# A change to a kernel

A Trainium2 kernel in raw Bass. Each change is traced through the code before it is run; then its result is given, and at the end why.

## The inputs

From the reference program:

~~~python
kernel_name = 'mk_sandwich_d1_jaxref_r8_2f93e9'
_drawn_inputs = setup_inputs
def setup_inputs(seed: int=0):
    np.random.seed(seed)
    _w = jnp.asarray
    def _L0_attn_setup():
        import math
        import jax, jax.numpy as jnp
        import numpy as np
        N_HEAD = 16
        key = jax.random.key(seed)
        k1, k2, k3, k4 = jax.random.split(key, 4)
        B, T, C, R = (4, 256, 128, 64)
        std = 0.02
        return {'hidden_states': jax.random.normal(k1, (B, T, C), dtype=jnp.float32), 'W_basis': jax.random.normal(k2, (R, C), dtype=jnp.float32) * std, 'W_v': jax.random.normal(k3, (C, C), dtype=jnp.float32) * std, 'b_v': jnp.zeros((C,), dtype=jnp.float32), 'W_o': jax.random.normal(k4, (C, C), dtype=jnp.float32) * std, 'b_o': jnp.zeros((C,), dtype=jnp.float32)}
    _L0_attn_in = _L0_attn_setup()
    def _L0_ffn_setup():
        import jax, jax.numpy as jnp
        import numpy as np
        D_IN, D_HID = (128, 512)
        def _ternary(key, shape):
            return jax.random.randint(key, shape, -1, 2).astype(jnp.float32)
        def _tlin(x, w, s):
            return jnp.einsum('bsi,oi->bso', x, w) * s
        key = jax.random.key(seed)
        ks = jax.random.split(key, 12)
        inv = lambda fan: 1.0 / np.sqrt(fan).astype(np.float32)
        return {'x': jax.random.normal(ks[0], (4, 256, D_IN), dtype=jnp.float32), 'w1_w': _ternary(ks[1], (D_HID, D_IN)), 'w1_s': jax.random.uniform(ks[2], (D_HID,), dtype=jnp.float32) * inv(D_IN), 'w2_w': _ternary(ks[3], (D_HID, D_IN)), 'w2_s': jax.random.uniform(ks[4], (D_HID,), dtype=jnp.float32) * inv(D_IN), 'h1_w': _ternary(ks[5], (D_HID, D_HID)), 'h1_s': jax.random.uniform(ks[6], (D_HID,), dtype=jnp.float32) * inv(D_HID), 'h2_w': _ternary(ks[7], (D_HID, D_HID)), 'h2_s': jax.random.uniform(ks[8], (D_HID,), dtype=jnp.float32) * inv(D_HID), 'w3_w': _ternary(ks[9], (D_IN, D_HID)), 'w3_s': jax.random.uniform(ks[10], (D_IN,), dtype=jnp.float32) * inv(D_HID)}
    _L0_ffn_in = _L0_ffn_setup()
    _d = {'L0_attn_hidden_states': _L0_attn_in['hidden_states'], 'L0_attn_W_basis': _L0_attn_in['W_basis'], 'L0_attn_W_v': _L0_attn_in['W_v'], 'L0_attn_b_v': _L0_attn_in['b_v'], 'L0_attn_W_o': _L0_attn_in['W_o'], 'L0_attn_b_o': _L0_attn_in['b_o'], 'L0_ffn_w1_w': _L0_ffn_in['w1_w'], 'L0_ffn_w1_s': _L0_ffn_in['w1_s'], 'L0_ffn_w2_w': _L0_ffn_in['w2_w'], 'L0_ffn_w2_s': _L0_ffn_in['w2_s'], 'L0_ffn_h1_w': _L0_ffn_in['h1_w'], 'L0_ffn_h1_s': _L0_ffn_in['h1_s'], 'L0_ffn_h2_w': _L0_ffn_in['h2_w'], 'L0_ffn_h2_s': _L0_ffn_in['h2_s'], 'L0_ffn_w3_w': _L0_ffn_in['w3_w'], 'L0_ffn_w3_s': _L0_ffn_in['w3_s']}
    _x0 = _d['L0_attn_hidden_states']
    _d['L0_attn_hidden_states'] = jax.random.normal(jax.random.fold_in(jax.random.key(seed), 1), (8, 1024, 128), dtype=_x0.dtype)
    del _x0
    return _d
def setup_inputs(seed=0):
    import zlib
    import numpy as np
    out = dict(_drawn_inputs(seed))
    spreads = {'L0_attn_b_v': (0.0, 0.1), 'L0_attn_b_o': (0.0, 0.1)}
    factors = {}
    for name, (base, spread) in spreads.items():
        noise = np.random.default_rng([zlib.crc32(name.encode()), seed]).standard_normal(out[name].shape)
        drawn = base * np.exp(spread * noise) if base else spread * noise
        out[name] = jnp.asarray(drawn.astype(out[name].dtype))
    for name, factor in factors.items():
        out[name] = (out[name] * factor).astype(out[name].dtype)
    return out
~~~

## The kernel

This version passes the check below. Parts that the changes do not touch are left out, as marked.

~~~python
from contextlib import ExitStack
import concourse.bass as bass
from concourse import mybir
F32 = mybir.dt.float32
F32R = mybir.dt.float32r
BF16 = mybir.dt.bfloat16
I32 = mybir.dt.int32
U32 = mybir.dt.uint32
ALU = mybir.AluOpType
ACT = mybir.ActivationFunctionType
AX_X = mybir.AxisListType.X
P = 128
BANK = 512
EPS = 1e-5
NEG = -3.0e38
def layer_kernel(nc, x, w_basis_dup_t, w_v, w_o_t, b_v, b_o, w_mlp_t, s_mlp, s_down, out):
    T = x.shape[1]
    B = x.shape[0]
    C = x.shape[2]
    R = w_basis_dup_t.shape[1] // 2
    HID = w_mlp_t.shape[1]
    KC = HID // P
    NT = T // P
    HALVES = T // BANK
    G = B * T // BANK
    GT = BANK // P
    SCALE = float(R) ** -0.5
    assert C == P and 2 * R == P and HALVES == 2 and B % 2 == 0
    half_tiles = [range(NT // 2), range(NT // 2, NT)]
# ... lines 30 to 36 left out
    NMX = len(max_chunks)
    W1, W2, WH1, WH2, W3 = 0, 1, 2, 2 + KC, 2 + 2 * KC
    WK = W3 + 1
    W_STEP = 3
    w_late = range(W_STEP * (B // 2 - 1), WK)
    assert w_mlp_t.shape[0] == WK * P and KC * C == HID
    with ExitStack() as ctx:
        def sb(name, shape, dt=F32, scope=ctx):
            return scope.enter_context(nc.sbuf_tensor(name, shape, dt))
        def sem(name):
            return ctx.enter_context(nc.semaphore(name))
        x_sb = sb("x_sb", [P, B * NT, C])
# ... lines 49 to 52 left out
        ident = sb("ident", [P, P])
# ... lines 54 to 60 left out
        ln_mean = sb("ln_mean", [P, NT])
        ln_var = sb("ln_var", [P, NT])
        ln_rstd = sb("ln_rstd", [P, NT])
# ... lines 64 to 72 left out
        o_sb = [sb(f"o_sb{p}", [P, NT, C + 1]) for p in range(2)]
        o_ln = sb("o_ln", [P, NT, C])
        xn2 = sb("xn2", [P, GT, C])
        xt_hi = sb("xt_hi", [P, 1, BANK], F32R)
        xt_lo = sb("xt_lo", [P, 1, BANK], F32R)
        with ExitStack() as one:
            w_raw = sb("w_raw", [P, WK, HID], F32, one)
            w_basis = sb("w_basis", [P, P], F32, one)
# ... lines 81 to 86 left out
            b_vo_bc = sb("b_vo_bc", [P, P], F32, one)
            xn = sb("xn", [P, NT, C], F32, one)
            xt = sb("xt", [P, T], F32, one)
            lat_hh = [sb(f"lat_hh{p}", [P, T], F32R, one) for p in range(2)]
            lat_hl = [sb(f"lat_hl{p}", [P, T], F32R, one) for p in range(2)]
            lat_l1 = [sb(f"lat_l1{p}", [R + 1, T], F32R, one) for p in range(2)]
            lat_hm = [sb(f"lat_hm{p}", [R + 1, T], F32R, one) for p in range(2)]
            values = [sb(f"values{p}", [P, NT, C + 1], F32, one) for p in range(2)]
            probs = sb("probs", [P, probs_cols], F32, one)
            row_max = sb("row_max", [P, 2, NT], F32, one)
        with ExitStack() as two:
# ... lines 98 to 108 left out
            y_ln = sb("y_ln", [P, GT, C], F32, two)
        with ExitStack() as one:
            ps = lambda name, shape: one.enter_context(nc.psum_tensor(name, shape, F32))
            ps_prep = ps("ps_prep", [P, 2, BANK])
            ps_max = ps("ps_max", [P, 2, BANK])
            ps_s = ps("ps_s", [P, 2, BANK])
            ps_o = ps("ps_o", [P, 2, BANK])
        with ExitStack() as two:
            ps = lambda name, shape: two.enter_context(nc.psum_tensor(name, shape, F32))
            ps_t = ps("ps_t", [P, GT, P])
            ps_y = ps("ps_y", [P, GT, P])
# ... lines 120 to 129 left out
        setup_dve = sem("setup_dve")
        pool_step = sem("pool_step")
        w_hi_ready = sem("w_hi_ready")
        w_lo_ready = sem("w_lo_ready")
        flag_step = sem("flag_step")
        ln1_step = sem("ln1_step")
        ln1_var = sem("ln1_var")
# ... lines 137 to 142 stand in the diff
        hi_ready = sem("hi_ready")
        hm_ready = sem("hm_ready")
        lo_ready = sem("lo_ready")
        val_done = sem("val_done")
        val_ready = sem("val_ready")
        max_scores_done = sem("max_scores_done")
        max_ready = sem("max_ready")
        max_joined = sem("max_joined")
        max_row_done = sem("max_row_done")
        max_row_ready = sem("max_row_ready")
# ... lines 153 to 158 left out
        post_ready = sem("post_ready")
# ... lines 160 to 163 left out
        both_ready = sem("both_ready")
# ... lines 165 to 194 left out
        def aggregate(v, steps, stats, mean, var, d, eps):
            n = C // 2
            v.tensor_tensor(mean, stats[:, :, 1], stats[:, :, 4], ALU.add)
            steps.then(v.tensor_tensor(d, stats[:, :, 1], stats[:, :, 4], ALU.subtract))
            v.tensor_scalar(mean, mean, 0.5, None, ALU.mult)
            v.scalar_tensor_tensor(out=var, in0=stats[:, :, 2], scalar=2 * n * eps,
                                   in1=stats[:, :, 5], op0=ALU.add, op1=ALU.add)
            steps.then(v.scalar_tensor_tensor(out=d, in0=d, scalar=0.25, in1=d, op0=ALU.mult, op1=ALU.mult))
            return v.scalar_tensor_tensor(out=var, in0=var, scalar=0.5 / n, in1=d,
                                          op0=ALU.mult, op1=ALU.add)
        AGGREGATE_STEPS = 2
        x_cols, y_cols = slice(0, GT), slice(GT, 2 * GT)
# ... lines 207 to 211 left out
        def _(sp):
            xr = x.rearrange("b (t p) c -> b p t c", p=P)
            def load_x(b, b_dram):
                sp.dma_start(x_sb[:, bass.ts(b, NT), :], xr[b_dram]).then_inc(x_loaded, 16)
            load_x(0, 0)
            for dst, src in ((w_basis[:], w_basis_dup_t), (w_v_sb[:], w_v), (w_o_sb[:], w_o_t),
                             (b_v_col[:], b_v), (b_o_bc[:], b_o.to_broadcast([P, C]))):
                sp.dma_start(dst, src).then_inc(w_attn_loaded, 16)
            for b in range(1, B):
# ... lines 221 to 226 left out
            outr = out.rearrange("b (h t p) c -> (b h) p t c", p=P, t=GT)
            with sp.Fori(0, G) as g:
                sp.wait_ge(out_ready, g + 1)
                sp.dma_start(outr[bass.ds(g, 1)].rearrange("g p t c -> (g p) t c"),
                             x_sb[:, bass.ts(g, GT), :]).then_inc(out_stored, 16)
            sp.wait_ge(out_stored, 16 * G)
        @block.gpsimd
        def _(pool):
            st = Steps(pool, pool_step, 0)
            st.then(pool.memset(ident[:], 0.0))
            st.then(pool.affine_select(out=ident[:], in_=ident[:], compare_op=ALU.not_equal, fill=1.0,
                                       base=0, pattern=[[-1, P]], channel_multiplier=1))
            st.then(pool.tensor_copy(ident_bf[:], ident[:]))
# ... lines 240 to 246 left out
            for p in range(2):
                st.then(pool.memset(values[p][:, :, C:C + 1], 1.0))
                st.then(pool.memset(lat_l1[p][R:R + 1, :].bitcast(F32), 1.0))
            pool.memset(minus_half[:], -0.5).then_inc(consts_ready, 1)
            def copy_hm(b, p):
                for h in range(HALVES):
                    s = slice(h * BANK, (h + 1) * BANK)
                    pool.wait_ge(hi_ready, HALVES * b + h + 1)
                    pool.tensor_tensor(lat_hm[p][0:R, s], lat_hh[p][0:R, s].bitcast(F32),
                                       ones[0:R, 0:1].to_broadcast([R, BANK]),
                                       ALU.mult).then_inc(hm_ready, 1)
            def rstd1(b):
                pool.wait_ge(ln1_var, b + 1)
                pool.tensor_tensor(ln_rstd[:], ln_var[:], minus_half[:], ALU.pow).then_inc(ln1_rstd, 1)
            def rstd_post(b):
                pool.wait_ge(post_var, b + 1)
                pool.tensor_tensor(post_rstd[:], post_v[:], minus_half[:], ALU.pow).then_inc(post_ready, 1)
            def add_x1(b):
                pool.wait_ge(o_ln_ready, b + 1)
                xs = x_sb[:, bass.ts(b, NT), :]
                pool.tensor_tensor(xs, xs, o_ln[:], ALU.add).then_inc(x1_ready, 1)
            def rstd_both(n, cols=slice(None)):
                pool.wait_ge(both_var, n + 1)
                pool.tensor_tensor(ln_rstd[:, cols], ln_var[:, cols], minus_half[:, cols],
                                   ALU.pow).then_inc(both_ready, 1)
            def lo_weights(k):
                pool.wait_ge(w_hi_ready, k + 1)
                w = bass.ds(k, 1)
                pool.tensor_tensor(w_lo[:, w], w_raw[:, w], w_hi[:, w].bitcast(F32),
                                   ALU.subtract).then_inc(w_lo_ready, 1)
            pool.wait_ge(consts_ready, 1)
# ... lines 278 to 290 stand in the diff
                if not first:
                    add_x1(b - 1)
            step(0, 0, [0, 1], first=True)
            step(1, 1, [2])
# ... lines 295 to 301 stand in the diff
                pool.wait_ge(y_ln_ready, g + 1)
                xs = x_sb[:, bass.ts(g, GT), :]
                pool.tensor_tensor(xs, xs, y_ln[:], ALU.add).then_inc(out_ready, 1)
            rstd_both(1, x_cols)
            rstd_post(B - 1)
            add_x1(B - 1)
            rstd_both(2, x_cols)
            with pool.Fori(2, G - 2) as g:
                rstd_both(g + 1)
                add_y(g - 2)
            for g in range(G - 2, G + 2):
                rstd_both(g + 1, y_cols)
# ... lines 314 to 334 stand in the diff
                        act.wait_ge(scores_done, NCH * b + n + 1)
                        at = probs_at[j] + q - j * P
                        act.activation(probs[:, at:at + width], ps_s[:, n % 2, 0:width], ACT.Exp,
                                       scale=SCALE).then_inc(probs_ready, 1)
# ... lines 339 to 348 stand in the diff
                w = bass.ds(k, 1)
                act.copy(w_hi[:, w], w_raw[:, w]).then_inc(w_hi_ready, 1)
# ... lines 351 to 369 stand in the diff
                exp(b, 4)
                copy_o(b, p, 3)
                exp(b, 5)
                if norm:
                    normalise(b + 2, 0)
                copy_o(b, p, 4)
                exp(b, 6)
                if norm:
                    normalise(b + 2, 1)
                if prep:
                    copy_o(b, p, 5)
# ... lines 381 to 396 stand in the diff
            step(B - 1, 1, prep=False, norm=False)
            def silu(g, c):
                act.wait_ge(g_done, KC * g + c + 1)
                act.activation(gate[:, c % 2, :], ps_g[:, c % 2, :], ACT.Silu,
                               scale=scales[:, 0, c:c + 1]).then_inc(gate_ready, 1)
            def hi_h1(g, c):
                act.wait_ge(gated, KC * g + c + 1)
                act.copy(h1_hi[:, c, :], h1_full[:, c, :]).then_inc(h1_hi_ready, 1)
# ... lines 405 to 410 left out
            def hi_h2(g, c):
                act.wait_ge(h2_act, KC * g + c + 1)
                act.copy(h2_hi[:, c, :], h2_full[:, c % 2, :]).then_inc(h2_hi_ready, 1)
# ... lines 414 to 419 left out
            def hi_h3(g, c):
                act.wait_ge(h3_act, KC * g + c + 1)
                act.copy(h3_hi[:, c, :], h3_full[:, c % 2, :]).then_inc(h3_hi_ready, 1)
# ... lines 423 to 426 left out
            def mlp_step(g, has_t=True, has_3=True, has_y=True, last_o=False):
                silu(g, 0)
                silu(g, 1)
                if last_o:
                    copy_o(B - 1, 1, NT - 3)
# ... lines 432 to 440 left out
                if last_o:
                    copy_o(B - 1, 1, NT - 2)
# ... lines 443 to 445 left out
                if last_o:
                    copy_o(B - 1, 1, NT - 1)
# ... lines 448 to 450 left out
                if has_t:
                    round_xt(g + 1)
# ... lines 453 to 464 left out
            with act.Fori(2, G - 1) as g:
# ... lines 466 to 474 left out
        def _(v):
            def setup():
                v.wait_ge(w_attn_loaded, 80)
                v.tensor_copy(b_v_bc[:], b_v_col[:].to_broadcast([P, P])).then_inc(setup_dve, 1)
                v.wait_ge(setup_pe, 1)
                v.tensor_copy(w_vo[:], ps_prep[:, 0, 0:P]).then_inc(setup_dve, 1)
                v.wait_ge(setup_pe, 2)
                v.tensor_tensor(b_vo_bc[:], ps_prep[:, 1, 0:P], b_o_bc[:], ALU.add).then_inc(setup_dve, 1)
            def ln1_stats(b, half):
                if half == 0:
                    v.wait_ge(x_loaded, 16 * (b + 1))
                for t in half_tiles[half]:
                    ins = v.bn_stats(bn[:, t, :], x_sb[:, bass.ds(b * NT + t, 1), :])
                ins.then_inc(ln1_step, 1)
            def ln1_variance(b):
                v.wait_ge(ln1_step, LN1_STEPS * b + 2)
                aggregate(v, Steps(v, ln1_step, LN1_STEPS * b + 2), bn[:], ln_mean[:], ln_var[:],
                          ln_t[:], EPS).then_inc(ln1_var, 1)
            def ln1_scale(b):
                v.wait_ge(ln1_rstd, b + 1)
                v.scalar_tensor_tensor(out=ln_bias[:], in0=ln_mean[:], scalar=-1.0, in1=ln_rstd[:],
                                       op0=ALU.mult, op1=ALU.mult).then_inc(ln1_ready, 1)
            def lo_lat(b, p):
                for h in range(HALVES):
                    s = slice(h * BANK, (h + 1) * BANK)
                    v.wait_ge(hi_ready, HALVES * b + h + 1)
                    v.tensor_copy(lat_hl[p][0:R, s], lat_hh[p][0:R, s])
                    v.tensor_tensor(lat_hl[p][R:P, s], ps_prep[R:P, h, :],
# ... lines 503 to 516 stand in the diff
                v.reduce_max(row_max[:, k // BANK, t:t + 1], ps_max[:, n % 2, 0:width],
                             AX_X).then_inc(max_ready, 1)
            def join_max(b):
                v.wait_ge(max_ready, NMX * (b + 1))
                two = slice(BANK // P, NT)
                v.tensor_tensor(row_max[:, 0, two], row_max[:, 0, two], row_max[:, 1, two],
                                ALU.max).then_inc(max_joined, 1)
            def post_stats(b, p, tiles):
                for t in tiles:
                    v.wait_ge(o_ready, NT * b + t + 1)
                    ins = v.bn_stats(post_bn[:, t, :], o_sb[p][:, t, 0:C])
                return ins
            def post_variance(b, p, ins):
                st = Steps(v, post_step, POST_STEPS * b)
                st.then(ins)
                r = o_sb[p][:, :, C]
                v.scalar_tensor_tensor(out=post_r2[:], in0=r, scalar=EPS, in1=r,
                                       op0=ALU.mult, op1=ALU.mult)
                st.then(aggregate(v, st, post_bn[:], post_mean[:], post_v[:], post_t[:], 0.0))
                v.tensor_tensor(post_v[:], post_v[:], post_r2[:], ALU.add).then_inc(post_var, 1)
            def post_normalise(b, p, tiles):
                for t in tiles:
                    ins = v.tensor_scalar(o_ln[:, t, :], o_sb[p][:, t, 0:C], post_mean[:, t:t + 1],
                                          post_rstd[:, t:t + 1], ALU.subtract, ALU.mult)
# ... lines 541 to 557 stand in the diff
                if not first:
# ... lines 559 to 581 stand in the diff
                return ins
            def both_variance(n, ins, cols=slice(None)):
                st = Steps(v, both_step, BOTH_STEPS * n)
                st.then(ins)
                aggregate(v, st, bn[:, cols], ln_mean[:, cols], ln_var[:, cols], ln_t[:, cols],
                          EPS).then_inc(both_var, 1)
            def normalise_x1(g, first=0):
                for t in range(GT):
                    a = first + t
                    ins = v.tensor_scalar(xn2[:, t, :], x_sb[:, bass.ds(g * GT + t, 1), :],
                                          ln_mean[:, a:a + 1], ln_rstd[:, a:a + 1],
                                          ALU.subtract, ALU.mult)
                ins.then_inc(xn2_ready, 1)
            def lo_xt(g):
                v.wait_ge(xt2_hi_ready, g + 1)
                v.tensor_tensor(xt_lo[:, 0, :], ps_t[:].rearrange("p t c -> p (t c)"),
                                xt_hi[:, 0, :].bitcast(F32), ALU.subtract).then_inc(xt2_ready, 1)
            def gate_h1(g, c):
                v.wait_ge(gate_ready, KC * g + c + 1)
                v.wait_ge(u_done, KC * g + c + 1)
                v.scalar_tensor_tensor(out=h1_full[:, c, :], in0=ps_u[:, c % 2, :],
                                       scalar=scales[:, 1, c:c + 1], in1=gate[:, c % 2, :],
                                       op0=ALU.mult, op1=ALU.mult).then_inc(gated, 1)
            def lo_h1(g, c):
                v.wait_ge(h1_hi_ready, KC * g + c + 1)
                v.tensor_tensor(h1_lo[:, c, :], h1_full[:, c, :], h1_hi[:, c, :].bitcast(F32),
                                ALU.subtract).then_inc(h1_ready, 1)
            def lo_h2(g, c):
                v.wait_ge(h2_hi_ready, KC * g + c + 1)
                v.tensor_tensor(h2_lo[:, c, :], h2_full[:, c % 2, :], h2_hi[:, c, :].bitcast(F32),
                                ALU.subtract).then_inc(h2_ready, 1)
            def lo_h3(g, c):
                v.wait_ge(h3_hi_ready, KC * g + c + 1)
                v.tensor_tensor(h3_lo[:, c, :], h3_full[:, c % 2, :], h3_hi[:, c, :].bitcast(F32),
                                ALU.subtract).then_inc(h3_ready, 1)
            def y_stats(g):
                v.wait_ge(y_back, g + 1)
                for t in range(GT):
                    ins = v.bn_stats(bn[:, GT + t, :], ps_y[:, t, :])
                return ins
            def normalise_y(g, first=False):
                if not first:
                    v.wait_ge(out_ready, g)
                for t in range(GT):
                    a = GT + t
                    ins = v.tensor_scalar(y_ln[:, t, :], ps_y[:, t, :], ln_mean[:, a:a + 1],
                                          ln_rstd[:, a:a + 1], ALU.subtract, ALU.mult)
                ins.then_inc(y_ln_ready, 1)
            def mlp_step(g, has_x=True, has_t=True, has_3=True, has_y=True, first_y=False,
# ... lines 631 to 639 left out
                if has_3 and has_x:
                    if wait_x1:
                        v.wait_ge(x1_ready, B)
                    ins = x1_stats(g + 2, 0)
# ... lines 644 to 646 left out
                if not has_3:
                    lo_h1(g, 3)
                    ins = x1_stats(g + 2, 0)
                cols = slice(None) if has_x and has_y else x_cols if has_x else y_cols
                both_variance(g + 1, ins, cols)
# ... lines 652 to 656 left out
                if last_post:
                    post_variance(B - 1, 1, post_stats(B - 1, 1, range(NT)))
                if has_3:
                    lo_h3(g - 1, 1)
                v.wait_ge(both_ready, g + 2)
# ... lines 662 to 665 left out
                if has_x:
                    normalise_x1(g + 2)
                if has_3:
                    lo_h3(g - 1, 3)
                for c in range(KC - 1):
                    lo_h2(g, c)
                    if last_post and c < 2:
# ... lines 673 to 693 stand in the diff
            with v.Fori(1, B // 2 - 1) as i:
# ... lines 695 to 710 stand in the diff
            mlp_step(2, first_y=True, wait_x1=True)
            with v.Fori(3, G - 2) as g:
                mlp_step(g)
            mlp_step(G - 2, has_x=False)
            mlp_step(G - 1, has_x=False, has_t=False)
            lo_h2(G - 1, KC - 1)
            both_variance(G + 1, y_stats(G - 2), y_cols)
            lo_h3(G - 1, 0)
            lo_h3(G - 1, 1)
            v.wait_ge(both_ready, G + 2)
# ... lines 721 to 723 left out
            both_variance(G + 2, y_stats(G - 1), y_cols)
            v.wait_ge(both_ready, G + 3)
            normalise_y(G - 1)
        @block.tensor
        def _(pe):
            pe.wait_ge(consts_ready, 1)
            pe.wait_ge(w_attn_loaded, 80)
            pe.matmul(ps_prep[:, 0, 0:P], w_v_sb[:], w_o_sb[:], start=True, stop=True).then_inc(setup_pe, 1)
# ... lines 732 to 760 stand in the diff
                    pe.wait_ge(lo_ready, HALVES * (b + 1))
                if n >= 2:
                    pe.wait_ge(max_ready, NMX * b + n - 1)
                end = (t + 1) * P
                own = k + width == end
                ins = pe.matmul(ps_max[:, n % 2, 0:width], lat_hh[p][:, t * P:end],
                                lat_hl[p][:, k:k + width], start=True, stop=not own)
                if own:
# ... lines 769 to 780 stand in the diff
            def scores(b, p, j):
                if j == 0:
                    pe.wait_ge(max_row_ready, HALVES * (b + 1))
                    pe.wait_ge(hm_ready, HALVES * (b + 1))
                for n, (jj, q, width) in enumerate(chunks):
                    if jj != j:
                        continue
                    if n >= 2:
                        pe.wait_ge(probs_ready, NCH * b + n - 1)
                    own = q == j * P
                    k = slice(j * P, (j + 1) * P)
                    pe.matmul(ps_s[:, n % 2, 0:width], lat_hh[p][:, k], lat_hl[p][:, q:q + width],
                              start=True, stop=False)
                    ins = pe.matmul(ps_s[:, n % 2, 0:width], lat_l1[p][:, k], lat_hm[p][:, q:q + width],
                                    start=False, stop=not own)
                    if own:
                        ins = pe.matmul(ps_s[:, n % 2, 0:P], ident_bf[:], mask_k[:], start=False, stop=True)
                    ins.then_inc(scores_done, 1)
            def attend(b, p, t):
                pe.wait_ge(probs_ready, NCH * b + chunks_to[t])
                if t >= 2:
                    pe.wait_ge(o_ready, NT * b + t - 1)
                for j in range(t + 1):
                    at = probs_at[j] + (t - j) * P
# ... lines 805 to 826 stand in the diff
                maxima(5)
                scores(b, p, 5)
                maxima(6)
                attend(b, p, 4)
                maxima(7)
                scores(b, p, 6)
                maxima(8)
                attend(b, p, 5)
                maxima(9, 10)
# ... lines 836 to 852 stand in the diff
            def transpose_x1(g):
                pe.wait_ge(xn2_ready, g + 1)
                for t in range(GT):
                    ins = pe.transpose(ps_t[:, t, :], xn2[:, t, :], ident[:])
                ins.then_inc(t2_done, 1)
# ... lines 858 to 868 stand in the diff
            scores(last, 1, NT - 1)
            pe.wait_ge(flag_step, 3)
            any_lo = pe.value_load(lo_flag[0:1, 0:1], min_val=0, max_val=1)
            def product(bank, weights, hi, lo, general, ready=None, before=0):
                for k, (chunk, cols) in enumerate(weights):
                    if ready is not None:
                        pe.wait_ge(ready, before + k + 1)
                    passes = [(w_hi, hi), (w_hi, lo)] + ([(w_lo, hi)] if general else [])
                    for n, (w, h) in enumerate(passes):
                        ins = pe.matmul(bank, w[:, chunk, cols], h[:, k, :], start=(k == 0 and n == 0),
                                        stop=(k == len(weights) - 1 and n == len(passes) - 1))
# ... lines 880 to 889 left out
            def hidden2(g, general, first=False):
                pe.wait_ge(h1_ready, KC * (g + 1))
                for c in range(KC):
                    if first and c < 2:
                        pe.wait_ge(o_ready, NT * B - 1 + c)
                    if c >= 2:
                        pe.wait_ge(h2_act, KC * g + c - 1)
                    elif not first:
# ... lines 898 to 907 left out
            def down(g, general, first=False):
                if not first:
# ... lines 910 to 912 left out
            def transpose_y(g):
                pe.wait_ge(yt_ready, g + 1)
                for t in range(GT):
                    ins = pe.transpose(ps_y[:, t, :], yt[:, t * P:(t + 1) * P], ident[:])
                ins.then_inc(y_back, 1)
            def mlp_step(g, general, has_t=True, has_3=True, has_y=True, first=False):
                if first:
                    pe.wait_ge(probs_ready, NCH * B)
                up(g, 0, general)
                up(g, 1, general)
                if first:
                    attend(last, 1, NT - 3)
# ... lines 925 to 928 left out
                if first:
                    attend(last, 1, NT - 2)
                    attend(last, 1, NT - 1)
# ... lines 932 to 936 left out
                hidden2(g, general, first)
                if has_3:
                    down(g - 1, general, not has_y)
            def mlp(general):
                mlp_step(0, general, has_3=False, has_y=False, first=True)
                mlp_step(1, general, has_y=False)
                with pe.Fori(2, G - 1) as g:
# ... lines 944 to 988 left out
~~~

## The check

Each version is built for the chip and then run in the instruction-level simulator with its race detector on. The run must end, and the outputs must be finite and agree with the reference within bounds. A version can fail by a data race, a semaphore race, a deadlock, NaN or inf, wrong values, a read of memory that it has not written, or a refusal by the build. The simulator fills memory that was never written with NaN and refuses most reads of bytes that still belong to an earlier tile.

## Change 1, to the kernel above

~~~diff
--- before.py
+++ after.py
@@ -137,6 +137,7 @@
         ln1_rstd = sem("ln1_rstd")
         ln1_ready = sem("ln1_ready")
         xn_ready = sem("xn_ready")
+        xn_dve_ready = sem("xn_dve_ready")
         t_done = sem("t_done")
         xt_ready = sem("xt_ready")
         lat_done = sem("lat_done")
@@ -278,13 +279,13 @@
             rstd1(0)
             rstd1(1)
             copy_hm(0, 0)
-            def step(b, p, weights=(), first=False):
+            def step(b, p, weights=(), first=False, last=False):
                 if not first:
                     rstd_post(b - 1)
                 copy_hm(b + 1, 1 - p)
                 for k in weights:
                     lo_weights(k)
-                if isinstance(b, int) and b == B - 2:
+                if last:
                     rstd_both(0)
                 else:
                     rstd1(b + 2)
@@ -295,7 +296,7 @@
             with pool.Fori(1, B // 2 - 1) as i:
                 step(2 * i, 0, [W_STEP * i, W_STEP * i + 1])
                 step(2 * i + 1, 1, [W_STEP * i + 2])
-            step(B - 2, 0, w_late)
+            step(B - 2, 0, w_late, last=True)
             rstd_post(B - 2)
             add_x1(B - 2)
             def add_y(g):
@@ -314,21 +315,20 @@
                 add_y(g - 2)
         @block.scalar
         def _(act):
-            def normalise(b, h):
+            def normalise(b, h, halves=1):
                 if h == 0:
                     act.wait_ge(ln1_ready, b + 1)
                 for t in half_tiles[h]:
                     ins = act.activation(xn[:, t, :], x_sb[:, bass.ds(b * NT + t, 1), :],
                                          ACT.Identity, bias=ln_bias[:, t:t + 1], scale=ln_rstd[:, t:t + 1])
-                ins.then_inc(xn_ready, 1)
+                ins.then_inc(xn_ready, halves)
             def copy_xt(b):
                 for h in range(HALVES):
                     act.wait_ge(t_done, HALVES * b + h + 1)
                     act.copy(xt[:, h * BANK:(h + 1) * BANK], ps_prep[:, h, :]).then_inc(xt_ready, 1)
-            def round_lat(b, p):
-                for h in range(HALVES):
-                    act.wait_ge(lat_done, HALVES * b + h + 1)
-                    act.copy(lat_hh[p][:, h * BANK:(h + 1) * BANK], ps_prep[:, h, :]).then_inc(hi_ready, 1)
+            def round_lat(b, p, h):
+                act.wait_ge(lat_done, HALVES * b + h + 1)
+                act.copy(lat_hh[p][:, h * BANK:(h + 1) * BANK], ps_prep[:, h, :]).then_inc(hi_ready, 1)
             def exp(b, j):
                 for n, (jj, q, width) in enumerate(chunks):
                     if jj == j:
@@ -339,10 +339,10 @@
             def copy_o(b, p, t):
                 act.wait_ge(o_done, NT * b + t + 1)
                 act.copy(o_sb[p][:, t, :], ps_o[:, t % 2, 0:C + 1]).then_inc(o_ready, 1)
-            def copy_max_row(b, p):
+            def copy_max_row(b, p, bank):
                 for h in range(HALVES):
                     act.wait_ge(max_row_done, HALVES * b + h + 1)
-                    act.mul(lat_hm[p][R:R + 1, h * BANK:(h + 1) * BANK], ps_prep[R:R + 1, h, :],
+                    act.mul(lat_hm[p][R:R + 1, h * BANK:(h + 1) * BANK], bank[R:R + 1, h, :],
                             -1.0).then_inc(max_row_ready, 1)
             def hi_weights(k):
                 act.wait_ge(w_mlp_loaded, 16)
@@ -351,19 +351,21 @@
             def round_xt(g):
                 act.wait_ge(t2_done, g + 1)
                 act.copy(xt_hi[:, 0, :], ps_t[:].rearrange("p t c -> p (t c)")).then_inc(xt2_hi_ready, 1)
-            def step(b, p, prep=True, norm=True, weights=()):
-                if prep:
+            def step(b, p, first=False, prep=True, norm=True, weights=()):
+                if prep and not first:
                     copy_xt(b + 1)
                 exp(b, 0)
-                if prep:
-                    round_lat(b + 1, 1 - p)
+                if prep and not first:
+                    round_lat(b + 1, 1 - p, 0)
                 exp(b, 1)
-                if not prep:
-                    round_xt(0)
+                if prep and not first:
+                    round_lat(b + 1, 1 - p, 1)
                 exp(b, 2)
                 copy_o(b, p, 0)
                 exp(b, 3)
                 copy_o(b, p, 1)
+                if not prep:
+                    round_xt(0)
                 for k in weights:
                     hi_weights(k)
                 copy_o(b, p, 2)
@@ -381,16 +383,21 @@
                 exp(b, 7)
                 if prep:
                     copy_o(b, p, 6)
-                    copy_max_row(b + 1, 1 - p)
+                    copy_max_row(b + 1, 1 - p, ps_prep)
                     copy_o(b, p, 7)
-            normalise(0, 0)
-            normalise(0, 1)
+            normalise(0, 0, HALVES)
             copy_xt(0)
-            round_lat(0, 0)
+            round_lat(0, 0, 0)
+            round_lat(0, 0, 1)
             normalise(1, 0)
             normalise(1, 1)
-            copy_max_row(0, 0)
-            with act.Fori(0, B // 2 - 1) as i:
+            copy_xt(1)
+            round_lat(1, 1, 0)
+            round_lat(1, 1, 1)
+            copy_max_row(0, 0, ps_o)
+            step(0, 0, first=True, weights=[0, 1])
+            step(1, 1, weights=[2])
+            with act.Fori(1, B // 2 - 1) as i:
                 step(2 * i, 0, weights=[W_STEP * i, W_STEP * i + 1])
                 step(2 * i + 1, 1, weights=[W_STEP * i + 2])
             step(B - 2, 0, norm=False, weights=w_late)
@@ -503,14 +510,13 @@
                                     lat_hh[p][R:P, s].bitcast(F32), ALU.subtract)
                     v.tensor_tensor(lat_l1[p][0:R, s], ps_prep[0:R, h, :],
                                     lat_hh[p][0:R, s].bitcast(F32), ALU.subtract).then_inc(lo_ready, 1)
-            def bias_values(b, p):
-                for h in range(HALVES):
-                    v.wait_ge(val_done, HALVES * b + h + 1)
-                    n = BANK // P
-                    v.tensor_tensor(values[p][:, h * n:(h + 1) * n, 0:C],
-                                    ps_prep[:, h, :].rearrange("p (t c) -> p t c", c=C),
-                                    b_vo_bc[:].unsqueeze(1).to_broadcast([P, n, C]),
-                                    ALU.add).then_inc(val_ready, 1)
+            def bias_values(b, p, h):
+                v.wait_ge(val_done, HALVES * b + h + 1)
+                n = BANK // P
+                v.tensor_tensor(values[p][:, h * n:(h + 1) * n, 0:C],
+                                ps_prep[:, h, :].rearrange("p (t c) -> p t c", c=C),
+                                b_vo_bc[:].unsqueeze(1).to_broadcast([P, n, C]),
+                                ALU.add).then_inc(val_ready, 1)
             def take_max(b, n):
                 t, k, width = max_chunks[n]
                 v.wait_ge(max_scores_done, NMX * b + n + 1)
@@ -541,17 +547,22 @@
                 if tiles[-1] == NT - 1:
                     ins.then_inc(o_ln_ready, 1)
             def prep_step(b, p, first=False, last=False):
-                if not last:
+                if last:
+                    stats = (x1_stats(0, 0), x1_stats(1, GT))[1]
+                else:
                     ln1_stats(b + 2, 0)
                     ln1_stats(b + 2, 1)
+                if not first:
+                    post_variance(b - 1, 1 - p, post_stats(b - 1, 1 - p, range(NT - 2, NT)))
                 lo_lat(b + 1, 1 - p)
                 take_max(b + 1, 0)
                 take_max(b + 1, 1)
-                bias_values(b + 1, 1 - p)
+                bias_values(b + 1, 1 - p, 0)
+                bias_values(b + 1, 1 - p, 1)
                 take_max(b + 1, 2)
                 take_max(b + 1, 3)
                 if last:
-                    both_variance(0, (x1_stats(0, 0), x1_stats(1, GT))[1])
+                    both_variance(0, stats)
                 else:
                     ln1_variance(b + 2)
                 take_max(b + 1, 4)
@@ -559,23 +570,19 @@
                     v.wait_ge(post_ready, b)
                     post_normalise(b - 1, 1 - p, half_tiles[0])
                 take_max(b + 1, 5)
-                if last:
-                    v.wait_ge(both_ready, 1)
-                    normalise_x1(0, 0)
-                else:
+                if not last:
                     ln1_scale(b + 2)
                 take_max(b + 1, 6)
                 post_stats(b, p, range(0, 3))
-                take_max(b + 1, 7)
-                if not first:
-                    post_normalise(b - 1, 1 - p, half_tiles[1])
-                take_max(b + 1, 8)
-                take_max(b + 1, 9)
+                for n in range(7, 10):
+                    take_max(b + 1, n)
                 post_stats(b, p, range(3, 5))
                 for n in range(10, NMX):
                     take_max(b + 1, n)
                 join_max(b + 1)
-                post_variance(b, p, post_stats(b, p, range(5, NT)))
+                if not first:
+                    post_normalise(b - 1, 1 - p, half_tiles[1])
+                post_stats(b, p, range(5, NT - 2))
             def x1_stats(g, first):
                 for t in range(GT):
                     ins = v.bn_stats(bn[:, first + t, :], x_sb[:, bass.ds(g * GT + t, 1), :])
@@ -673,21 +680,28 @@
                         if c == 0:
                             v.wait_ge(post_ready, B)
                         post_normalise(B - 1, 1, half_tiles[c])
-            for b in range(2):
-                if b:
-                    v.wait_ge(xn_ready, HALVES * b)
-                ln1_stats(b, 0)
-                ln1_stats(b, 1)
-                ln1_variance(b)
-                if b == 0:
-                    setup()
-                ln1_scale(b)
+            ln1_stats(0, 0)
+            ln1_stats(0, 1)
+            ln1_variance(0)
+            setup()
+            ln1_scale(0)
+            for t in half_tiles[1]:
+                ins = v.tensor_scalar(xn[:, t, :], x_sb[:, t, :], ln_mean[:, t:t + 1],
+                                      ln_rstd[:, t:t + 1], ALU.subtract, ALU.mult)
+            ins.then_inc(xn_dve_ready, 1)
+            v.wait_ge(xn_ready, HALVES)
+            ln1_stats(1, 0)
+            ln1_stats(1, 1)
+            ln1_variance(1)
             lo_lat(0, 0)
-            take_max(0, 0)
-            take_max(0, 1)
-            bias_values(0, 0)
-            for n in range(2, NMX):
+            for n in range(NMX):
                 take_max(0, n)
+                if n == 0:
+                    ln1_scale(1)
+                if n == 3:
+                    bias_values(0, 0, 0)
+                if n == 4:
+                    bias_values(0, 0, 1)
             join_max(0)
             prep_step(0, 0, first=True)
             prep_step(1, 1)
@@ -695,16 +709,19 @@
                 for p in range(2):
                     prep_step(2 * i + p, p)
             prep_step(B - 2, 0, last=True)
+            post_variance(B - 2, 0, post_stats(B - 2, 0, range(NT - 2, NT)))
+            v.wait_ge(both_ready, 1)
+            normalise_x1(0, 0)
             v.wait_ge(w_lo_ready, WK)
             v.tensor_reduce(lo_max[:], w_lo[:].rearrange("p k n -> p (k n)").bitcast(U32),
                             AX_X, ALU.max).then_inc(flag_step, 1)
-            v.wait_ge(post_ready, B - 1)
-            post_normalise(B - 2, 0, range(NT))
             v.wait_ge(flag_step, 2)
             v.tensor_scalar(lo_flag[:], ps_prep[0:1, 1, 0:1], 0.0, None,
                             ALU.is_gt).then_inc(flag_step, 1)
             lo_xt(0)
             normalise_x1(1, GT)
+            v.wait_ge(post_ready, B - 1)
+            post_normalise(B - 2, 0, range(NT))
             v.wait_ge(s_loaded, 32)
             mlp_step(0, has_3=False, has_y=False, last_post=True)
             mlp_step(1, has_y=False)
@@ -732,29 +749,23 @@
             pe.wait_ge(setup_dve, 1)
             pe.matmul(ps_prep[:, 1, 0:P], b_v_bc[:], w_o_sb[:], start=True, stop=True).then_inc(setup_pe, 1)
             pe.wait_ge(setup_dve, 3)
-            def transpose_x(b, first=False):
-                if not first:
-                    pe.wait_ge(max_row_ready, HALVES * b)
-                for t in range(NT):
-                    h, c = divmod(t * P, BANK)
-                    if c == 0:
-                        pe.wait_ge(xn_ready, HALVES * b + h + 1)
+            def transpose_x(b, h):
+                pe.wait_ge(xn_ready, HALVES * b + h + 1)
+                for t in half_tiles[h]:
+                    c = t * P - h * BANK
                     ins = pe.transpose(ps_prep[:, h, c:c + P], xn[:, t, :], ident[:])
-                    if c + P == BANK:
-                        ins.then_inc(t_done, 1)
-            def latents(b):
-                for h in range(HALVES):
-                    pe.wait_ge(xt_ready, HALVES * b + h + 1)
-                    pe.matmul(ps_prep[:, h, :], w_basis[:], xt[:, h * BANK:(h + 1) * BANK],
-                              start=True, stop=True).then_inc(lat_done, 1)
-            def make_values(b):
-                pe.wait_ge(lo_ready, HALVES * (b + 1))
-                for t in range(NT):
-                    h, c = divmod(t * P, BANK)
+                ins.then_inc(t_done, 1)
+            def latents(b, h):
+                pe.wait_ge(xt_ready, HALVES * b + h + 1)
+                pe.matmul(ps_prep[:, h, :], w_basis[:], xt[:, h * BANK:(h + 1) * BANK],
+                          start=True, stop=True).then_inc(lat_done, 1)
+            def make_values(b, h):
+                pe.wait_ge(lo_ready, HALVES * b + h + 1)
+                for t in half_tiles[h]:
+                    c = t * P - h * BANK
                     ins = pe.matmul(ps_prep[:, h, c:c + P], xt[:, t * P:(t + 1) * P], w_vo[:],
                                     start=True, stop=True)
-                    if c + P == BANK:
-                        ins.then_inc(val_done, 1)
+                ins.then_inc(val_done, 1)
             def max_scores(b, p, n):
                 t, k, width = max_chunks[n]
                 if n == 0:
@@ -769,12 +780,12 @@
                     ins = pe.matmul(ps_max[:, n % 2, width - P:width], ident_bf[:], mask_q[:],
                                     start=False, stop=True)
                 ins.then_inc(max_scores_done, 1)
-            def lay_max(b):
+            def lay_max(b, bank):
                 pe.wait_ge(max_joined, b + 1)
                 pe.wait_ge(val_ready, HALVES * (b + 1))
                 for t in range(NT):
                     h, c = divmod(t * P, BANK)
-                    ins = pe.matmul(ps_prep[R:R + 1, h, c:c + P], row_max[:, 0, t:t + 1], ident[:],
+                    ins = pe.matmul(bank[R:R + 1, h, c:c + P], row_max[:, 0, t:t + 1], ident[:],
                                     start=True, stop=True)
                     if c + P == BANK:
                         ins.then_inc(max_row_done, 1)
@@ -805,22 +816,29 @@
                     ins = pe.matmul(ps_o[:, t % 2, 0:C + 1], probs[:, at:at + P], values[p][:, j, :],
                                     start=(j == 0), stop=(j == t))
                 ins.then_inc(o_done, 1)
-            def prep_step(b, p):
+            def prep_step(b, p, first=False):
                 def maxima(*ns):
                     for n in ns:
                         max_scores(b + 1, 1 - p, n)
-                transpose_x(b + 1)
+                if not first:
+                    pe.wait_ge(max_row_ready, HALVES * (b + 1))
+                    transpose_x(b + 1, 0)
+                    transpose_x(b + 1, 1)
                 scores(b, p, 0)
-                latents(b + 1)
+                if not first:
+                    latents(b + 1, 0)
                 scores(b, p, 1)
+                if not first:
+                    latents(b + 1, 1)
+                scores(b, p, 2)
                 attend(b, p, 0)
-                scores(b, p, 2)
                 attend(b, p, 1)
                 scores(b, p, 3)
+                attend(b, p, 2)
                 maxima(0, 1)
-                make_values(b + 1)
+                make_values(b + 1, 0)
+                make_values(b + 1, 1)
                 maxima(2, 3)
-                attend(b, p, 2)
                 scores(b, p, 4)
                 maxima(4)
                 attend(b, p, 3)
@@ -836,17 +854,28 @@
                 scores(b, p, 7)
                 maxima(11)
                 attend(b, p, 6)
-                lay_max(b + 1)
+                lay_max(b + 1, ps_prep)
                 attend(b, p, 7)
-            transpose_x(0, True)
-            latents(0)
-            max_scores(0, 0, 0)
-            max_scores(0, 0, 1)
-            make_values(0)
-            for n in range(2, NMX):
+            transpose_x(0, 0)
+            pe.wait_ge(xn_dve_ready, 1)
+            transpose_x(0, 1)
+            latents(0, 0)
+            latents(0, 1)
+            for n in range(NMX):
                 max_scores(0, 0, n)
-            lay_max(0)
-            with pe.Fori(0, B // 2 - 1) as i:
+                if n == 3:
+                    make_values(0, 0)
+                if n == 4:
+                    make_values(0, 1)
+                if 6 <= n < 8:
+                    pe.wait_ge(val_ready, n - 5)
+                    transpose_x(1, n - 6)
+                if 8 <= n < 10:
+                    latents(1, n - 8)
+            lay_max(0, ps_o)
+            prep_step(0, 0, first=True)
+            prep_step(1, 1)
+            with pe.Fori(1, B // 2 - 1) as i:
                 for p in range(2):
                     prep_step(2 * i + p, p)
             prep_step(B - 2, 0)
@@ -858,11 +887,12 @@
             last = B - 1
             scores(last, 1, 0)
             scores(last, 1, 1)
-            transpose_x1(0)
             for t in range(NT - 3):
                 attend(last, 1, t)
                 scores(last, 1, t + 2)
-                if t == 2:
+                if t == 1:
+                    transpose_x1(0)
+                if t == NT - 4:
                     pe.wait_ge(flag_step, 1)
                     pe.matmul(ps_prep[0:1, 1, 0:1], lo_max[:], ones[:, 0:1], start=True,
                               stop=True).then_inc(flag_step, 1)
~~~

### Trace

1. Hunks in order.
- New semaphore `xn_dve_ready`.
- Pool `step` takes `last`, replacing the test `b == B - 2`.
- ACT: `normalise` can increment `xn_ready` by `halves`. `round_lat` handles one half. `copy_max_row` takes a bank. `round_xt(0)` moves after `copy_o(b, p, 1)`. The prologue now prepares batch 1 up to `round_lat(1, 1, 1)`, and steps 0 and 1 are peeled.
- DVE: `bias_values` goes per half. `post_variance(b - 1)` moves into step b. `post_normalise` of half 1 moves after `join_max`. `x1_stats` moves first in the last step. In the prologue DVE writes `xn` tiles 4..7. The tail is reordered.
- PE: `transpose_x`, `latents` and `make_values` go per half. Batch 1 transposes and latents run in the prologue, `lay_max(0, ps_o)` uses `ps_o`, steps 0 and 1 are peeled, and the tail moves `transpose_x1(0)` and the flag matmul.

2. Constants: B=8, NT=8, HALVES=2, GT=4, KC=4, G=16, WK=11. Weights are 0,1 then 2 in the peeled steps, 3..5 at i=1, 6..8 at i=2 (the Fori ends at 3), and 9,10 late. ACT and Pool agree on all 11. Pool passes `last=True` only at b=6, as the old test did.

3. Who writes `xn` for batch 0? ACT tiles 0..3, with `xn_ready` going 0 to 2 on the last tile; DVE tiles 4..7, then `xn_dve_ready` 1. PE `transpose_x(0, 0)` needs xn_ready>=1. It then executes `pe.wait_ge(xn_dve_ready, 1)` before half 1, which also needs >=2. Batch 1 brings 3 and 4, matching `HALVES * b + h + 1`. An increment of 2 on an activation is new. The Trainium skill's overview lists compute semaphores as stepping by 1, in contrast with 16 for DMA; no printed line shows a refusal of 2, so a small build risk stays.

4. Does DVE have its operands? `ln1_scale(0)` waits ln1_rstd>=1, so `ln_rstd` is written, and `ln_mean` precedes `ln1_var`. Operands are SBUF [P,C] tensors with [P,1] scalars starting at partition 0: legal. Can Pool's `rstd1(1)` overwrite `ln_rstd` early? It waits ln1_var>=2, which follows `v.wait_ge(xn_ready, HALVES)` (ACT finished) and comes behind DVE's own reads on its FIFO queue. `ln_bias` is rewritten only by `ln1_scale(1)`, after that same wait. Closed.

5. `xn` reuse: ACT `normalise(1, *)` follows `copy_xt(0)`, which waited t_done 1 and 2, so both transposes, including the DVE-written half, are finished.

6. Prologue banks of `ps_prep`. Bank h: transpose, `copy_xt` (xt_ready h+1), `latents(0, h)`, `round_lat`, `lo_lat` after hi_ready, `make_values(0, h)` after lo_ready h+1, `bias_values` giving val_ready h+1, then `transpose_x(1, h)` after `pe.wait_ge(val_ready, n - 5)`: 1 at n=6, 2 at n=7. Each reuse has a wait. Can `copy_xt(1)` overwrite `xt` while `make_values(0)` reads it? It waits t_done 3 and 4, whose transposes sit behind val_ready 1 and 2, hence behind val_done. Latents of batch 1 wait xt_ready 3 and 4 and then stay in `ps_prep`. `lay_max(0, ps_o)` leaves them alone, and `lo_lat(1, 1)` reads them in step 0.

7. Does the prologue hang? DVE order: `lo_lat(0)`, take 0, `ln1_scale(1)`, takes 1..3, bias 0, take 4, bias 1, takes 5 onward. PE order: maxima 0..3, values 0, maxima 4, values 1, maxima 5, 6. Maximum 3 needs max_ready 2, and maximum 6 needs 5, which is take 4. `transpose_x(1, 0)` needs xn_ready 3, hence ln1_ready 2, hence Pool `rstd1(1)`; none depends on PE's later work. ACT waits lat_done 3 and 4 before `copy_max_row(0, 0, ps_o)`, and PE supplies those at n=8 and 9, before `lay_max`. No cycle.

8. `ps_o` as row bank: PE writes row 64 in both banks, and ACT reads after max_row_done 1 and 2. `attend(0, 0, 0)` comes after `scores(0, 0, 0)`, which waits max_row_ready>=2. Both reads are complete and attend starts with start=True. Closed.

9. Steps 0 and 1 with `first`. Step 0 skips transpose, copy, latents and round on both engines; lo_ready 4 comes from `lo_lat(1, 1)`. In step 1, PE waits max_row_ready>=4, from `copy_max_row(1, 0 or 1, ps_prep)` in step 0, before transposing batch 2 into `ps_prep`; t_done 5 then lets `copy_xt(2)` run. `xn` batch 2 was written in step 0 after t_done 4. Counts match.

10. Middle step, b=3. PE: scores 0, latents half 0, scores 1, latents half 1, scores 2, attend 0, attend 1, scores 3, attend 2. ACT: copy_xt, exp 0, round half 0, exp 1, round half 1, exp 2, copy_o 0, exp 3, copy_o 1. With two chunks for j=0..3, scores 2 needs probs 4 (exp 1), scores 3 needs probs 6 (exp 2), and attend 2 needs copy_o 0. Each is issued earlier on its peer. ACT's exp 4 follows copy_o 2, whose attend precedes scores 4 on PE. The `chunks_to` definition is left out, but only chunks through the current j are needed. No hang.

11. `o_sb` reuse is the sharp question: `post_normalise(b - 1)` half 1 now follows `join_max(b + 1)`, and ACT rewrites that buffer in step b+1. Tiles 0..3 are read before the join, which gates step b+1 through lay_max and max_row_ready. Tiles 4..7 are rewritten from `copy_o(b + 1, 1 - p, 4)`, after PE maxima(0) waited on `lo_lat(b + 2)`, which DVE issues after the late normalise. Closed for ordinary steps. For batch 7 there is no such maxima: `copy_o(7, 1, 4)` follows attend 4, after `transpose_x1(0)` at t=1, which waits xn2_ready 1. DVE raises that after `prep_step(6)`. Closed too.

12. Post statistics. Step b covers tiles 0..5, and step b+1 covers 6,7 before any new `post_bn` write. `post_variance(b)` follows `post_normalise(b - 1)` on DVE and first waits, in `st.then(ins)`, for a later `bn_stats`, so `post_mean` is safe. `post_rstd` is rewritten only after the new post_var. Is `o_ln` overwritten while Pool reads it? `post_normalise(b - 1)` waits post_ready b; Pool issues that after `add_x1(b - 2)`. The tensors use the same partition split per core, and completion requires all cores. In step 6 the post_variance argument is batch 5, and batch 6 comes after; post_var reaches 7 as Pool expects.

13. Pool cycle: `rstd_post(b - 1)` now precedes a post_var made in step b. It needs `copy_o(b - 1, 7)` only. `copy_hm(b + 1)` is needed only by scores of b+1. `add_x1` waits for the late normalise, after everything DVE needs from Pool in that step. Closed.

14. Last prep: early `x1_stats` reads batch 0 in `x_sb`; `add_x1(0)` was in Pool step 1, ordered by post_ready 2. Its last instruction is passed to `both_variance(0, stats)`, counted once. `ln_mean` and `ln_rstd` are rewritten after batch 7 maxima began, so ACT's `normalise(7)` is over.

15. Tail: `normalise_x1(0, 0)`, transpose at t=1, ACT `round_xt(0)` after copy_o 1, then copy_o 2. PE's attend 2 and scores 4 do not need `round_xt`. The flag matmul at t=4 follows flag_step 1; DVE waits 2, PE later 3. `ps_t` and the flag cell: copy_max_row(7) ended before scores 0. `normalise_x1(1, GT)` overwrites `xn2` after `lo_xt(0)` waited xt2_hi_ready 1, hence t2_done. `post_normalise(B - 2)` moves later, reads `o_sb[0]`, and nothing rewrites that.

16. Weighing: no suspicion led to a fault. The riskiest new access is the late read of `o_sb` tiles 4..7, closed by lo_ready and, for batch 7, by `pe.wait_ge(xn2_ready, g + 1)`. The remaining doubt is the increment of 2 and the left-out lines. The forecast is that the version passes.

Verdict before the run: it passes the check (chance of passing: 87 in 100).

### Result

The version passed the check.

## Why change 1 passed

A near version failed with a semaphore race:

~~~text
SemaphoreRace: PE (I-2641) waits for semaphore $116 xn_ready >= 1, which can be met by DVE (I-1283) (incremented it to 1) and also by Activation (I-347) (incremented it to 2): on hardware the wait may pass after either.
~~~

From that version to this one:

~~~diff
--- before.py
+++ after.py
@@ -138,4 +138,5 @@
         ln1_ready = sem("ln1_ready")
         xn_ready = sem("xn_ready")
+        xn_dve_ready = sem("xn_dve_ready")
         t_done = sem("t_done")
         xt_ready = sem("xt_ready")
@@ -315,5 +316,5 @@
         @block.scalar
         def _(act):
-            def normalise(b, h):
+            def normalise(b, h, halves=1):
                 if h == 0:
                     act.wait_ge(ln1_ready, b + 1)
@@ -321,5 +322,5 @@
                     ins = act.activation(xn[:, t, :], x_sb[:, bass.ds(b * NT + t, 1), :],
                                          ACT.Identity, bias=ln_bias[:, t:t + 1], scale=ln_rstd[:, t:t + 1])
-                ins.then_inc(xn_ready, 1)
+                ins.then_inc(xn_ready, halves)
             def copy_xt(b):
                 for h in range(HALVES):
@@ -385,5 +386,5 @@
                     copy_max_row(b + 1, 1 - p, ps_prep)
                     copy_o(b, p, 7)
-            normalise(0, 0)
+            normalise(0, 0, HALVES)
             copy_xt(0)
             round_lat(0, 0, 0)
@@ -688,5 +689,5 @@
                 ins = v.tensor_scalar(xn[:, t, :], x_sb[:, t, :], ln_mean[:, t:t + 1],
                                       ln_rstd[:, t:t + 1], ALU.subtract, ALU.mult)
-            ins.then_inc(xn_ready, 1)
+            ins.then_inc(xn_dve_ready, 1)
             v.wait_ge(xn_ready, HALVES)
             ln1_stats(1, 0)
@@ -857,4 +858,5 @@
                 attend(b, p, 7)
             transpose_x(0, 0)
+            pe.wait_ge(xn_dve_ready, 1)
             transpose_x(0, 1)
             latents(0, 0)
~~~

Batch 0 of `xn` has two producers: ACT writes tiles 0 to 3 and DVE writes tiles 4 to 7. It could most easily have broken at `transpose_x(0, 0)`, which waits `xn_ready >= 1` and then reads the ACT tiles.

In the near version both engines incremented `xn_ready` by 1. The message names exactly this: DVE (I-1283) can bring it to 1 and Activation (I-347) to 2, so the wait of PE (I-2641) may be met by DVE alone, with the ACT tiles still unwritten. That is the rule the message points to: an increment that could stand in for one that a wait counts must be ordered after the wait or after the increments that it counts.

Here DVE signals through `ins.then_inc(xn_dve_ready, 1)`, so only ACT raises `xn_ready`. `pe.wait_ge(xn_dve_ready, 1)` stands between the two transposes and covers the DVE tiles.

`normalise(0, 0, HALVES)` adds 2 at once. That keeps `HALVES * b + h + 1` right for batch 1 (3 and 4) and later batches, and makes `v.wait_ge(xn_ready, HALVES)` mean that ACT has finished reading `ln_bias` and `ln_rstd`. The chip's behaviour in the near version was not run.

The trace in hindsight. The forecast was right. Step 3 decided it: it lists both writers, the jump from 0 to 2 and the separate wait. It does not ask which engine could meet a shared `xn_ready >= 1`, the near version's fault, and step 16 ranks `o_sb` as riskiest instead.

Step 13 is false twice. "now precedes a post_var made in step b": `rstd_post(b - 1)` waits for that increment, `post_var >= b`. "It needs `copy_o(b - 1, 7)` only": DVE first issues `ln1_stats(b + 2, 0)`, which waits on `x_loaded`, in every step but the last.

The result settles step 3's doubt about an increment of 2: build and simulator accept it. Step 10's two chunks for j = 0 to 3 rest on left-out definitions.

To carry over. When a buffer filled by one engine is split between two, check each wait on its ready semaphore for increments from both engines. If the second producer gets its own semaphore, check that the first one's counts still match the later waits.
